# A change to a kernel

A Trainium2 kernel in raw Bass. Each change is traced through the code before it is run; then its result is given, and at the end why.

## The inputs

From the reference program:

~~~python
kernel_name = 'mk_dlrm_tower_d1_rec_r8_e1c05f'
~~~

The reference program's inputs, by name, type and shape:

~~~text
dense_ctx: float32 [2048, 16]
ids: int32 [2048, 40]
tbl_0: float32 [12500, 64]
tbl_1: float32 [1000, 64]
tbl_2: float32 [1250, 64]
tbl_3: float32 [1000, 64]
tbl_4: float32 [12500, 64]
tbl_5: float32 [12500, 64]
tbl_6: float32 [1250, 64]
tbl_7: float32 [1250, 64]
tbl_8: float32 [12500, 64]
tbl_9: float32 [1250, 64]
tbl_10: float32 [125000, 64]
tbl_11: float32 [125000, 64]
tbl_12: float32 [1000, 64]
tbl_13: float32 [12500, 64]
tbl_14: float32 [1250, 64]
tbl_15: float32 [12500, 64]
tbl_16: float32 [12500, 64]
tbl_17: float32 [12500, 64]
tbl_18: float32 [1000, 64]
tbl_19: float32 [12500, 64]
tbl_20: float32 [1250, 64]
tbl_21: float32 [12500, 64]
tbl_22: float32 [1250, 64]
tbl_23: float32 [1000, 64]
tbl_24: float32 [1000, 64]
tbl_25: float32 [12500, 64]
tbl_26: float32 [12500, 64]
tbl_27: float32 [12500, 64]
tbl_28: float32 [1000, 64]
tbl_29: float32 [1250, 64]
tbl_30: float32 [1000, 64]
tbl_31: float32 [1250, 64]
tbl_32: float32 [1000, 64]
tbl_33: float32 [12500, 64]
tbl_34: float32 [1250, 64]
tbl_35: float32 [1000, 64]
tbl_36: float32 [12500, 64]
tbl_37: float32 [1250, 64]
tbl_38: float32 [1250, 64]
tbl_39: float32 [1250, 64]
W_top1: float32 [796, 512]
b_top1: float32 [512]
W_top2: float32 [512, 256]
b_top2: float32 [256]
W_top3: float32 [256, 1]
L0_rec_param: float32 [64, 780, 64]
~~~

## The kernel

This version passes the check below.

~~~python
import numpy as np
import concourse.bass as bass
import concourse.mybir as mybir
FIELDS, E, BATCH, DENSE = 40, 64, 2048, 16
H1, H2 = 512, 256
P = 128
B = 512
CHUNKS = BATCH // B
ROWT = B // P
KP = FIELDS // 2
TILES = [(k, i) for k in range(KP) for i in range(2 * k + 1)]
NT = len(TILES)
NP = NT // 2
WT = 4
NW = NT // WT
ZT = 64
NZ = -(-NT // ZT)
LAST_ROWS_FREE = 8
G_SLOTS, Q_SLOTS, W_SLOTS, T_SLOTS, R_SLOTS = 10, 4, 5, 3, 6
W_ON_VECTOR = (1, 3)
W_ON_POOL = tuple(s for s in range(W_SLOTS) if s not in W_ON_VECTOR)
SUMS = 4
def pair_index(i, j):
    return i * FIELDS - i * (i + 1) // 2 + j - i - 1
def z_row(t, half):
    block, u = divmod(t, ZT)
    return block * P + 32 * (u % 4) + 2 * (u // 4) + half
EARLY_K = 4
EARLY_W = 4
def prep_at(k):
    return (k * k - 12) // 2
def low_at(k):
    return min(prep_at(k) + 1, k * k // 2)
def build(nc, dense_t, ids, tables, w_tiles, w1, b1, w2, b2, w3, y):
    from contextlib import ExitStack
    f32, f32r, i32 = mybir.dt.float32, mybir.dt.float32r, mybir.dt.int32
    ALU, ACT = mybir.AluOpType, mybir.ActivationFunctionType
    with ExitStack() as ctx:
        def sb(name, shape, dt=f32):
            return ctx.enter_context(nc.sbuf_tensor(name, shape, dt))
        def sem(name):
            return ctx.enter_context(nc.semaphore(name))
        ids_all = sb("ids_all", [P, BATCH // P, FIELDS], i32)
        ids_early = sb("ids_early", [P, ROWT, FIELDS // 2], i32)
        ids_late = sb("ids_late", [P, ROWT, FIELDS // 2], i32)
        rows = sb("rows", [P, G_SLOTS, ROWT, 2 * E])
        ident = sb("ident", [P, 8 + P])
        ones = sb("ones", [P, 62])
        q = sb("q", [P, Q_SLOTS, B])
        p = sb("p", [P, FIELDS - 1, B], f32r)
        w_raw = sb("w_raw", [P, W_SLOTS, WT * P])
        w_hi = sb("w_hi", [P, W_SLOTS, WT * P], f32r)
        w_lo = sb("w_lo", [P, W_SLOTS, WT * P], f32r)
        product = sb("product", [P, R_SLOTS, 2, B])
        z = sb("z", [P, NZ, B])
        h1 = product[:, 0:H1 // P // 2, :, :].rearrange("p s h b -> p (s h) b")
        dense_sb = sb("dense_sb", [DENSE, B])
        w1_sb = sb("w1_sb", [P, NZ, H1])
        w2_sb = sb("w2_sb", [P, H1 // P, H2])
        w3_sb = sb("w3_sb", [P, H2 // P])
        b1_sb = sb("b1_sb", [P, H1 // P])
        b2_sb = sb("b2_sb", [P, H2 // P])
        h2 = z[:, 0:H2 // P, :]
        y_sb = sb("y_sb", [1, B])
        t_ps = ctx.enter_context(nc.psum_tensor("t_ps", [P, T_SLOTS, 2, B], f32))
        z_ps = ctx.enter_context(nc.psum_tensor("z_ps", [P, B], f32))
        x_ps = ctx.enter_context(nc.psum_tensor("x_ps", [P, B], f32))
        ids_in = sem("ids_in")
        layers_in = sem("layers_in")
        dense_in = sem("dense_in")
        y_out = sem("y_out")
        ident_ready = sem("ident_ready")
        ones_ready = sem("ones_ready")
        ids_ready = sem("ids_ready")
        lookups_begun = sem("lookups_begun")
        raw_in = [sem(f"raw_in{s}") for s in range(W_SLOTS)]
        rows_in = [sem(f"rows_in{s}") for s in range(G_SLOTS)]
        x_ready = sem("x_ready")
        lo_vector = sem("lo_vector")
        lo_pool = sem("lo_pool")
        FREE_X, FREE_V, FREE_P, FREE_L = G_SLOTS, len(W_ON_VECTOR), len(W_ON_POOL), 2
        e_hi = sem("e_hi")
        e_ready = sem("e_ready")
        hi_ready = sem("hi_ready")
        t_ready = sem("t_ready")
        product_ready = sem("product_ready")
        summed = sem("summed")
        z_ready = sem("z_ready")
        layer_ps = sem("layer_ps")
        layer_sb = sem("layer_sb")
        PIECES = H1 // P + H2 // P + 1
        block = ctx.enter_context(nc.Block())
        def lo_of(g):
            turn, s = divmod(g, W_SLOTS)
            if s in W_ON_VECTOR:
                return lo_vector, len(W_ON_VECTOR) * KW, len(W_ON_VECTOR) * turn + W_ON_VECTOR.index(s), FREE_V
            return lo_pool, len(W_ON_POOL) * KW, len(W_ON_POOL) * turn + W_ON_POOL.index(s), FREE_P
        def layer_bank(piece):
            return t_ps[:, piece // 2 % T_SLOTS, piece % 2, :]
        KW = NW // W_SLOTS
        @block.sync
        def _(sp):
            sp.dma_start(ids_all[:], ids.rearrange("(t p) f -> p t f", p=P)).then_inc(ids_in, 16)
            def load_granules(c, j):
                for s in range(W_SLOTS):
                    free, _, n, _ = lo_of(s)
                    per_turn = len(W_ON_VECTOR) if s in W_ON_VECTOR else len(W_ON_POOL)
                    sp.wait_ge(free, c * (per_turn * KW) + j * per_turn + (n + 1))
                    col = j * (W_SLOTS * WT * P) + s * WT * P
                    for half in range(2):
                        sp.dma_start(w_raw[64 * half:64 * half + 64, s, :], w_tiles[:, bass.ds(col, WT * P)])\
                          .then_inc(raw_in[s], 16)
            load_granules(0, 0)
            sp.dma_start(w1_sb[:], w1).then_inc(layers_in, 16)
            sp.dma_start(b1_sb[:], b1).then_inc(layers_in, 16)
            sp.dma_start(w2_sb[:], w2).then_inc(layers_in, 16)
            sp.dma_start(b2_sb[:], b2).then_inc(layers_in, 16)
            sp.dma_start(w3_sb[:], w3).then_inc(layers_in, 16)
            with sp.Fori(1, KW) as j:
                load_granules(0, j)
            with sp.Fori(1, CHUNKS) as c:
                with sp.Fori(0, KW) as j:
                    load_granules(c, j)
        @block.gpsimd
        def _(pool):
            def copy_ids(c, late, nth):
                dst = ids_late if late else ids_early
                src = ids_all[:, bass.ds(c * ROWT, ROWT), (FIELDS // 2) * late:(FIELDS // 2) * (late + 1)]
                nc.gpsimd.tensor_copy(dst[:], src).then_inc(ids_ready, 1)
                pool.wait_ge(ids_ready, nth)
                pool.sem_inc(lookups_begun, 1)
            def lookup(c, k, m):
                t, h = divmod(m, 2)
                if m == 0:
                    pool.wait_ge(x_ready, c * KP + (k + 1))
                    pool.sem_inc(lookups_begun, 1)
                late, col = divmod(2 * k + h, FIELDS // 2)
                idx = (ids_late if late else ids_early)[:, t, col:col + 1]
                nc.gpsimd.indirect_dma_start(
                    rows[:, k % G_SLOTS, t, h * E:(h + 1) * E], None, tables[2 * k + h],
                    bass.IndirectOffsetOnAxis(idx, axis=0)).then_inc(rows_in[k % G_SLOTS], 16)
            def low_weights(c, g):
                s = g % W_SLOTS
                pool.wait_ge(hi_ready, c * NW + (g + 1))
                nc.gpsimd.tensor_tensor(w_lo[:, s, :], w_raw[:, s, :], w_hi[:, s, :].bitcast(f32),
                                        ALU.subtract).then_inc(lo_pool, 1)
            def chunk(c, first, last):
                for n in range(NP):
                    if n == 0 and not first:
                        copy_ids(c, 1, c * 2 + 2)
                    if n == NP // 2 and not last:
                        copy_ids(c + 1, 0, c * 2 + 3)
                    for k in range(KP):
                        for m in range(2 * ROWT):
                            if k >= KP // 2 or first:
                                at = (k - KP // 2) * 10 + m if not first else min(max(0, (k * k - 12) // 2 - 12), 9 * k)
                                if at == n:
                                    lookup(c, k, m)
                            if k < KP // 2 and not last and NP // 2 + 10 * k + m == n:
                                lookup(c + 1, k, m)
                    for g in range(NW):
                        if g % W_SLOTS in W_ON_POOL and max(0, 2 * g - 5) == n:
                            low_weights(c, g)
            pool.wait_ge(ids_in, 16)
            copy_ids(0, 0, 1)
            copy_ids(0, 1, 2)
            pool.sem_inc(lo_pool, FREE_P)
            nc.gpsimd.memset(ident[:], 0.0).then_inc(ident_ready, 1)
            pool.wait_ge(ident_ready, 1)
            nc.gpsimd.affine_select(out=ident[:], in_=ident[:], compare_op=ALU.not_equal, fill=1.0, base=8,
                                    pattern=[[-1, 8 + P]], channel_multiplier=1).then_inc(ident_ready, 1)
            pool.wait_ge(ident_ready, 2)
            chunk(0, True, False)
            with pool.Fori(1, CHUNKS - 1) as c:
                chunk(c, False, False)
            chunk(CHUNKS - 1, False, True)
        @block.scalar
        def _(act):
            def high_parts(c, k):
                act.wait_ge(x_ready, c * KP + (FREE_X + k + 1))
                if k >= Q_SLOTS:
                    act.wait_ge(product_ready, c * NP + (k - Q_SLOTS + 1) ** 2 // 2 + 1)
                x = x_ps[:, :]
                nc.scalar.copy(p[0:64, 2 * k, :], x[0:64, :])
                if 2 * k + 1 < FIELDS - 1:
                    nc.scalar.copy(p[64:128, 2 * k + 1, :], x[64:128, :])
                nc.scalar.copy(q[:, k % Q_SLOTS, :], x).then_inc(e_hi, 1)
            def high_weights(c, g):
                s = g % W_SLOTS
                if g >= W_SLOTS:
                    act.wait_ge(t_ready, c * NP + 2 * (g - W_SLOTS) + 2)
                act.wait_ge(raw_in[s], c * (32 * KW) + 32 * (g // W_SLOTS + 1))
                nc.scalar.copy(w_hi[:, s, :], w_raw[:, s, :]).then_inc(hi_ready, 1)
            def keep_z(c, block_):
                act.wait_ge(summed, c * NP + min((block_ + 1) * ZT // 2, NP))
                nc.scalar.copy(z[:, block_, :], z_ps[:, :]).then_inc(z_ready, 1)
            def chunk(c, last):
                act.dma_start(dense_sb[:], dense_t[:, bass.ds(c * B, B)]).then_inc(dense_in, 16)
                for n in range(NP):
                    for k in range(EARLY_K, KP):
                        if prep_at(k) == n:
                            high_parts(c, k)
                    for g in range(EARLY_W, NW):
                        if max(0, 2 * g - 6) == n:
                            high_weights(c, g)
                    for blk in range(NZ - 1):
                        if (blk + 1) * ZT // 2 + 1 == n:
                            keep_z(c, blk)
                keep_z(c, NZ - 1)
                if not last:
                    for g in range(EARLY_W):
                        high_weights(c + 1, g)
                act.wait_ge(layers_in, 80)
                for m in range(H1 // P):
                    if not last:
                        high_parts(c + 1, m)
                    act.wait_ge(layer_ps, c * PIECES + (m + 1))
                    nc.scalar.activation(h1[:, m, :], layer_bank(m), ACT.Relu, bias=b1_sb[:, m:m + 1])\
                      .then_inc(layer_sb, 1)
                for m in range(H2 // P):
                    act.wait_ge(layer_ps, c * PIECES + (H1 // P + m + 1))
                    nc.scalar.activation(h2[:, m, :], layer_bank(H1 // P + m), ACT.Relu, bias=b2_sb[:, m:m + 1])\
                      .then_inc(layer_sb, 1)
                act.wait_ge(layer_ps, c * PIECES + PIECES)
                nc.scalar.copy(y_sb[:], layer_bank(PIECES - 1)[0:1, :]).then_inc(layer_sb, 1)
                act.wait_ge(layer_sb, c * PIECES + (FREE_L + PIECES))
                act.dma_start(y[:, bass.ds(c * B, B)], y_sb[:]).then_inc(y_out, 16)
                act.wait_ge(y_out, c * 16 + 16)
            act.sem_inc(layer_sb, FREE_L)
            for g in range(EARLY_W):
                high_weights(0, g)
            for k in range(EARLY_K):
                high_parts(0, k)
            with act.Fori(0, CHUNKS - 1) as c:
                chunk(c, False)
            chunk(CHUNKS - 1, True)
        @block.vector
        def _(dve):
            def low_parts(c, k):
                dve.wait_ge(e_hi, c * KP + (k + 1))
                x = x_ps[:, :]
                last = nc.vector.tensor_tensor(p[64:128, 2 * k, :], x[0:64, :], p[0:64, 2 * k, :].bitcast(f32),
                                               ALU.subtract)
                if 2 * k + 1 < FIELDS - 1:
                    last = nc.vector.tensor_tensor(p[0:64, 2 * k + 1, :], x[64:128, :],
                                                   p[64:128, 2 * k + 1, :].bitcast(f32), ALU.subtract)
                last.then_inc(e_ready, 1)
            def low_weights(c, g):
                s = g % W_SLOTS
                dve.wait_ge(hi_ready, c * NW + (g + 1))
                nc.vector.tensor_tensor(w_lo[:, s, :], w_raw[:, s, :], w_hi[:, s, :].bitcast(f32),
                                        ALU.subtract).then_inc(lo_vector, 1)
            def products(c, n):
                k0, k1 = TILES[2 * n][0], TILES[2 * n + 1][0]
                if n >= R_SLOTS:
                    dve.wait_ge(summed, c * NP + (n - R_SLOTS + 1))
                dve.wait_ge(t_ready, c * NP + (n + 1))
                out, t = product[:, n % R_SLOTS, :, :], t_ps[:, n % T_SLOTS, :, :]
                if k0 == k1:
                    both = q[:, k0 % Q_SLOTS:k0 % Q_SLOTS + 1, :].to_broadcast([P, 2, B])
                    nc.vector.tensor_tensor(out, t, both, ALU.mult).then_inc(product_ready, 1)
                else:
                    nc.vector.tensor_tensor(out[:, 0, :], t[:, 0, :], q[:, k0 % Q_SLOTS, :], ALU.mult)
                    nc.vector.tensor_tensor(out[:, 1, :], t[:, 1, :], q[:, k1 % Q_SLOTS, :], ALU.mult)\
                      .then_inc(product_ready, 1)
            dve.sem_inc(lo_vector, FREE_V)
            nc.vector.memset(ones[:], 0.0).then_inc(ones_ready, 1)
            dve.wait_ge(ones_ready, 1)
            nc.vector.memset(ones[0:64, 30:31], 1.0).then_inc(ones_ready, 1)
            nc.vector.memset(ones[64:128, 31:32], 1.0).then_inc(ones_ready, 1)
            def chunk(c, last):
                for n in range(NP):
                    for k in range(EARLY_K, KP):
                        if low_at(k) == n:
                            low_parts(c, k)
                    for g in range(NW):
                        if g % W_SLOTS in W_ON_VECTOR and max(0, 2 * g - 5) == n:
                            low_weights(c, g)
                    products(c, n)
                if not last:
                    for k in range(EARLY_K):
                        low_parts(c + 1, k)
            for k in range(EARLY_K):
                low_parts(0, k)
            with dve.Fori(0, CHUNKS - 1) as c:
                chunk(c, False)
            chunk(CHUNKS - 1, True)
        @block.tensor
        def _(pe):
            def transpose_rows(c, k):
                if k >= 1:
                    pe.wait_ge(e_ready, c * KP + k)
                pe.wait_ge(rows_in[k % G_SLOTS],
                           c * (KP // G_SLOTS * 128) + 128 * (k // G_SLOTS + 1))
                for t in range(ROWT):
                    last = nc.tensor.transpose(x_ps[:, t * P:(t + 1) * P],
                                               rows[:, k % G_SLOTS, t, :], ident[:, 8:8 + P])
                last.then_inc(x_ready, 1)
            def multiply(c, n):
                g = 2 * n // WT
                if 2 * n % WT == 0:
                    done, per_chunk, nth, start = lo_of(g)
                    pe.wait_ge(done, c * per_chunk + (start + nth + 1))
                if n >= T_SLOTS:
                    pe.wait_ge(product_ready, c * NP + (n - T_SLOTS + 1))
                for h in range(2):
                    k, i = TILES[2 * n + h]
                    if i == 0:
                        pe.wait_ge(e_ready, c * KP + (k + 1))
                    w = slice((2 * n + h) % WT * P, ((2 * n + h) % WT + 1) * P)
                    nc.tensor.matmul(t_ps[:, n % T_SLOTS, h, :], w_lo[:, g % W_SLOTS, w], p[:, i, :],
                                     start=True, stop=False)
                    last = nc.tensor.matmul(t_ps[:, n % T_SLOTS, h, :], w_hi[:, g % W_SLOTS, w], p[:, i, :],
                                            start=False, stop=True)
                last.then_inc(t_ready, 1)
            def sum_features(c, n):
                if 2 * n == (NZ - 1) * ZT:
                    pe.wait_ge(dense_in, c * 16 + 16)
                pe.wait_ge(product_ready, c * NP + (n + 1))
                for h in range(2):
                    blk, u = divmod(2 * n + h, ZT)
                    group, s = u % 4, u // 4
                    if u == 0 and blk >= 1:
                        pe.wait_ge(z_ready, c * NZ + blk)
                    last_of_group = min(ZT, NT - blk * ZT) // 4 - 1
                    last = nc.tensor.matmul(z_ps[32 * group:32 * group + 32, :],
                                            ones[:, 30 - 2 * s:62 - 2 * s], product[:, n % R_SLOTS, h, :],
                                            start=(s == 0), stop=(s == last_of_group))
                    if blk == NZ - 1 and u == 0:
                        nc.tensor.matmul(z_ps[0:32, :], ident[0:DENSE, 0:32], dense_sb[:, :],
                                         start=False, stop=False)
                last.then_inc(summed, 1)
            def layer(c, first_piece, pieces, weights, x, kt, early):
                for m in range(pieces):
                    piece = first_piece + m
                    if early:
                        transpose_rows(c + 1, m)
                    for j in range(kt):
                        last = nc.tensor.matmul(layer_bank(piece), weights[:, j, m * P:(m + 1) * P],
                                                x[:, j, :], start=(j == 0), stop=(j == kt - 1))
                    last.then_inc(layer_ps, 1)
            pe.sem_inc(x_ready, FREE_X)
            pe.wait_ge(ident_ready, 2)
            pe.wait_ge(ones_ready, 3)
            def chunk(c, last):
                pe.wait_ge(layer_sb, c * PIECES + FREE_L)
                for n in range(NP):
                    for k in range(EARLY_K, KP):
                        if prep_at(k) == n:
                            transpose_rows(c, k)
                    multiply(c, n)
                    if n % SUMS == 0 and n > 0:
                        for s in range(n - SUMS, n):
                            sum_features(c, s)
                for n in range(NP - SUMS, NP):
                    sum_features(c, n)
                pe.wait_ge(layers_in, 80)
                pe.wait_ge(z_ready, c * NZ + NZ)
                layer(c, 0, H1 // P, w1_sb, z, NZ, not last)
                pe.wait_ge(layer_sb, c * PIECES + (FREE_L + H1 // P))
                layer(c, H1 // P, H2 // P, w2_sb, h1, H1 // P, False)
                pe.wait_ge(layer_sb, c * PIECES + (FREE_L + PIECES - 1))
                for j in range(H2 // P):
                    mm = nc.tensor.matmul(layer_bank(PIECES - 1)[0:1, :], w3_sb[:, j:j + 1], h2[:, j, :],
                                          start=(j == 0), stop=(j == H2 // P - 1))
                mm.then_inc(layer_ps, 1)
            for k in range(EARLY_K):
                transpose_rows(0, k)
            with pe.Fori(0, CHUNKS - 1) as c:
                chunk(c, False)
            chunk(CHUNKS - 1, True)
def kernel(**inputs):
    import concourse.bacc as bacc
    from concourse.bass_utils import run_bass_kernel_spmd
    a = {n: np.asarray(v) for n, v in inputs.items()}
    param = a["L0_rec_param"]
    w_tiles = np.zeros((E, NT, 2, E), param.dtype)
    w1 = np.zeros((NZ * P, H1), a["W_top1"].dtype)
    for t, (k, i) in enumerate(TILES):
        for half in range(2):
            if i < 2 * k + half:
                w_tiles[:, t, half] = param[:, pair_index(i, 2 * k + half)].T
                w1[z_row(t, half)] = a["W_top1"][pair_index(i, 2 * k + half)]
    at = (NZ - 1) * P + LAST_ROWS_FREE
    w1[at:at + DENSE] = a["W_top1"][FIELDS * (FIELDS - 1) // 2:]
    def by_partition(x):
        return np.ascontiguousarray(x.reshape(-1, P, x.shape[-1]).transpose(1, 0, 2))
    arrays = {
        "dense_t": np.ascontiguousarray(a["dense_ctx"].T),
        "ids": np.ascontiguousarray(a["ids"]),
        "w_tiles": w_tiles.reshape(E, NT * P),
        "w1": by_partition(w1),
        "b1": np.ascontiguousarray(a["b_top1"].reshape(-1, P).T),
        "w2": by_partition(a["W_top2"]),
        "b2": np.ascontiguousarray(a["b_top2"].reshape(-1, P).T),
        "w3": np.ascontiguousarray(a["W_top3"].reshape(-1, P).T),
    }
    for f in range(FIELDS):
        arrays[f"tbl_{f}"] = np.ascontiguousarray(a[f"tbl_{f}"])
    nc = bacc.Bacc("TRN2", target_bir_lowering=False, num_devices=1)
    d = {n: nc.dram_tensor(n, v.shape, mybir.dt.from_np(v.dtype), kind="ExternalInput").ap()
         for n, v in arrays.items()}
    y = nc.dram_tensor("y", (1, BATCH), mybir.dt.float32, kind="ExternalOutput").ap()
    build(nc, d["dense_t"], d["ids"], [d[f"tbl_{f}"] for f in range(FIELDS)], d["w_tiles"],
          d["w1"], d["b1"], d["w2"], d["b2"], d["w3"], y)
    r = run_bass_kernel_spmd(nc, [arrays], core_ids=[0])
    return r.results[0]["y"].reshape(BATCH, 1)
~~~

## The check

Each version is built for the chip and then run in the instruction-level simulator with its race detector on. The run must end, and the outputs must be finite and agree with the reference within bounds. A version can fail by a data race, a semaphore race, a deadlock, NaN or inf, wrong values, a read of memory that it has not written, or a refusal by the build. The simulator fills memory that was never written with NaN and refuses most reads of bytes that still belong to an earlier tile. The race detector takes semaphore waits and drains, with what follows from them, as order. Queue order serves between TensorE's matmuls and transposes, except in the row-tile case below; on another engine it does not order a compute instruction's write after an earlier compute instruction's read, whatever the distance. It also counts as data races, when nothing orders them, two engines on one PSUM bank and 32-partition quadrant, reads included; two matmuls from different row tiles of one tiling mode into one bank and quadrant; and two Pool instructions in which different Q7 cores both read or both write the same 16 partitions, the cores being counted from each operand's start partition. A wait on an engine's compute instruction covers its earlier compute instructions. Most reads of SBUF or PSUM bytes last written under another tensor's name are refused, padding included.

## Change 1, to the kernel above

~~~diff
--- before.py
+++ after.py
@@ -17,9 +17,10 @@
 NZ = -(-NT // ZT)
 LAST_ROWS_FREE = 8
 G_SLOTS, Q_SLOTS, W_SLOTS, T_SLOTS, R_SLOTS = 10, 4, 5, 3, 6
-W_ON_VECTOR = (1, 3)
+W_ON_VECTOR = (3,)
 W_ON_POOL = tuple(s for s in range(W_SLOTS) if s not in W_ON_VECTOR)
 SUMS = 4
+LAG = 1
 def pair_index(i, j):
     return i * FIELDS - i * (i + 1) // 2 + j - i - 1
 def z_row(t, half):
@@ -144,6 +145,10 @@
                 pool.wait_ge(hi_ready, c * NW + (g + 1))
                 nc.gpsimd.tensor_tensor(w_lo[:, s, :], w_raw[:, s, :], w_hi[:, s, :].bitcast(f32),
                                         ALU.subtract).then_inc(lo_pool, 1)
+            def lookup_at(k, m, first):
+                if first:
+                    return 0 if k < 4 else min(max(k * k // 2 - 12, 4 * k - 15), 11 * k // 2)
+                return (k - KP // 2) * 10 + m if k >= KP // 2 else -1
             def chunk(c, first, last):
                 for n in range(NP):
                     if n == 0 and not first:
@@ -152,15 +157,17 @@
                         copy_ids(c + 1, 0, c * 2 + 3)
                     for k in range(KP):
                         for m in range(2 * ROWT):
-                            if k >= KP // 2 or first:
-                                at = (k - KP // 2) * 10 + m if not first else min(max(0, (k * k - 12) // 2 - 12), 9 * k)
-                                if at == n:
-                                    lookup(c, k, m)
+                            if lookup_at(k, m, first) == n:
+                                lookup(c, k, m)
+                        if first and n == 0 and k < 2:
+                            for g in FIRST_LOWS[k]:
+                                low_weights(c, g)
                             if k < KP // 2 and not last and NP // 2 + 10 * k + m == n:
                                 lookup(c + 1, k, m)
                     for g in range(NW):
-                        if g % W_SLOTS in W_ON_POOL and max(0, 2 * g - 5) == n:
+                        if g % W_SLOTS in W_ON_POOL and max(0, 2 * g - 5) == n and not (first and g < 3):
                             low_weights(c, g)
+            FIRST_LOWS = [[g for g in gs if g in W_ON_POOL] for gs in ((0,), (1, 2))]
             pool.wait_ge(ids_in, 16)
             copy_ids(0, 0, 1)
             copy_ids(0, 1, 2)
@@ -204,7 +211,7 @@
                         if max(0, 2 * g - 6) == n:
                             high_weights(c, g)
                     for blk in range(NZ - 1):
-                        if (blk + 1) * ZT // 2 + 1 == n:
+                        if (blk + 1) * ZT // 2 + LAG == n:
                             keep_z(c, blk)
                 keep_z(c, NZ - 1)
                 if not last:
@@ -349,10 +356,10 @@
                         if prep_at(k) == n:
                             transpose_rows(c, k)
                     multiply(c, n)
-                    if n % SUMS == 0 and n > 0:
-                        for s in range(n - SUMS, n):
+                    if (n - LAG + 1) % SUMS == 0 and n - LAG + 1 >= SUMS:
+                        for s in range(n - LAG + 1 - SUMS, n - LAG + 1):
                             sum_features(c, s)
-                for n in range(NP - SUMS, NP):
+                for n in range((NP - LAG) // SUMS * SUMS, NP):
                     sum_features(c, n)
                 pe.wait_ge(layers_in, 80)
                 pe.wait_ge(z_ready, c * NZ + NZ)
~~~

### Trace

1. The diff, hunk by hunk.
- Constants: `W_ON_VECTOR` goes from `(1, 3)` to `(3,)`, so `W_ON_POOL` becomes (0, 1, 2, 4). This touches `lo_vector`, `lo_pool` and the `w_lo` writers. `LAG = 1` is new.
- `lookup_at(k, m, first)` is new and sets when Pool issues each `lookup(c, k, m)` (`rows`, `rows_in`, `x_ready`, `ids_early`, `ids_late`); the lookups for the next chunk, `lookup(c + 1, k, m)`, keep their own condition.
- The body of Pool's `chunk`: the lookup condition changes, a `FIRST_LOWS` block is inserted, and granules below 3 are skipped in the ordinary place when `first`.
- `FIRST_LOWS` is defined after `chunk` and before its calls.
- ACT: `keep_z` is placed with `LAG`.
- PE: the `sum_features` batches and the tail range use `LAG`.

2. Sizes: NT = 400, NP = 200, NW = 100, KW = 20, KP = 20, CHUNKS = 4. With the new split, FREE_P = 4 and FREE_V = 1. `lo_of` gives 80 increments per chunk on `lo_pool` and 20 on `lo_vector`. Sync waits for `c*80 + j*4 + n + 1` on Pool slots. At c = 0, j = 0 that is 1 to 4, met by `pool.sem_inc(lo_pool, FREE_P)`. At j = 1, slot 0 asks for 5, which is the first low part (g = 0). For g = 99, s = 4 and turn 19, so PE waits for 4 + 79 + 1 = 84, the last increment. Slot 3 on `lo_vector` asks for j + 1, starting from 1. The counts agree.

3. Are the Pool low parts in slot order? Slot 1 now belongs to Pool. `FIRST_LOWS` filters `((0,), (1, 2))` by membership in `W_ON_POOL`, giving [[0], [1, 2]]. With `first` and n = 0, Pool issues lookup k=0, low 0, lookup k=1, low 1, low 2, then lookups 2 and 3. Granule 4 follows at n = 3. `not (first and g < 3)` prevents repeats. The order 0, 1, 2, 4 matches `nth`. The name is resolved at call time, after its assignment. `tensor_tensor` on Pool reads and writes SBUF only, so the operands are legal.

4. Can those early low parts block chunk 0? low 0 waits `hi_ready >= 1`. ACT issues `high_weights(0, 0..3)` before its first `high_parts`, waiting only on `raw_in`, which follows the free counts of step 2. No lookup is needed, so they proceed.

5. Chunk 0 lookups under the new schedule: k = 0..3 at n = 0, k = 4 at 1, k = 5 at 5, k = 6 at 9, k = 7 at 13, k = 8 at 20, k = 9 at 28, k = 10 at 38, k = 18 at 99, k = 19 at 104. PE transposes at `prep_at`: k = 4 at 2, 5 at 6, 6 at 12, 9 at 34, 10 at 44. Each lookup is early enough. Lookup 10 waits `x_ready >= 11`, which is 10 free plus transpose 0. Lookup 19 waits 20, transpose 9. Chunk 0 lookups do not cycle.

6. Lookup 19 comes after `copy_ids(1, 0, 3)` at n = 100. Does that copy overwrite `ids_early` under a running lookup k = 9? The last `x_ready` wait before it is lookup 18's, for 19, covering only transpose 8. Pool has also run low g = 52 at n = 99, whose `hi_ready` wait reaches 53. ACT's `high_weights(0, 52)` waited `t_ready` 2*47 + 2 = 96, so PE's multiply n = 95 is complete. That comes after transpose 9 (n = 34), which waited on `rows_in[9]`. The copy is ordered.

7. ACT's placement `(blk + 1) * ZT // 2 + LAG` equals the old `+ 1`. In PE the condition becomes n % 4 == 0 and n >= 4, summing n-4..n-1. The tail starts at 199 // 4 * 4 = 196. Both sequences are identical to the passing code.

8. The statement issuing lookups for the next chunk deserves its indentation count. `for k` is at 20 spaces, `for m` at 24, `if lookup_at(...)` at 28. The inserted `if first and n == 0 and k < 2:` is at 24, so it ends the `for m` loop; its `for g in FIRST_LOWS[k]:` is at 28. The unchanged line `if k < KP // 2 and not last and NP // 2 + 10 * k + m == n:` is still at 28. Which block owns it? It now belongs to the inserted `if`, after the `for g` loop, rather than to `for m`.

9. Does it ever fire? It is evaluated only with n = 0 and k of 0 or 1, with m left at 7. The tested sum is 100 + 7 = 107 or 117, never 0. So `lookup(c + 1, k, m)` is never issued. Does `lookup_at` cover those fields instead? For `first` False and k < 10 it returns -1, which no n in range(200) equals. Therefore chunks 1 to 3 get no lookups for k = 0..9.

10. The removed lookups also carried `x_ready` waits. Could `copy_ids(1, 1, 4)` overwrite `ids_late` under lookup k = 19 of chunk 0? Low g = 99 at n = 193 waits for hi 99, whose `t_ready` wait is 190. PE's multiply 189 follows transpose 19 at n = 174, which waited for those rows. No race arises here.

11. Following the missing increments: in `layer(0, 0, ..., early=True)`, PE runs `transpose_rows(1, 0)`. It waits `rows_in[0] >= 1*256 + 128*1 = 384`. Slot 0 received k = 0 (8 × 16 = 128) and k = 10 (128) in chunk 0, total 256. Only k = 0 of chunk 1 was meant to bring 384.

12. Can a later Pool instruction fill it? Chunk 1 begins with `copy_ids(1, 1, 4)`, then `lookup(1, 10, 0)` at n = 0, since (10 - 10)*10 + 0 = 0. It waits `x_ready >= 20 + 11 = 31`. Chunk 0 left 10 + 20 = 30. The 31st increment is exactly transpose(1, 0), on which PE is stopped. Pool waits for PE and PE waits for Pool. No other engine increments either semaphore. ACT then stops in `high_parts(1, 0)` on `x_ready` 31, and Vector on `e_hi` 21.

13. Weighing: low-part ownership, early copies and summation order all close. The next-chunk lookups were swallowed by the inserted block. The resulting wait cycle is met at the end of chunk 0, on every schedule, before chunk 1 can produce results. No NaN or wrong value is consumed first, because the semaphore wait stops the transpose. The forecast is a deadlock.

Verdict before the run: it deadlocks (chance of passing: 2 in 100).

### Result

The version deadlocked.

~~~text
DeadlockException: Deadlock detected!
simulate(): machine quiescent with 45 timeline(s) still parked — deadlock:
  core 0 I-2702: parked on SemWait { wait: SyncWait { sync_type: semaphore, id: 123, ant_name: Some("x_ready"), wait_mode: sem_ge_reg, wait_value: None, wait_reg: Some("Activation_tmp_2699") }, receive_overhead_ns: 8 }
  core 0 I-4363: parked on SemWait { wait: SyncWait { sync_type: semaphore, id: 126, ant_name: Some("e_hi"), wait_mode: sem_ge_reg, wait_value: None, wait_reg: Some("DVE_tmp_4360") }, receive_overhead_ns: 7 }
  core 0 I-7571: parked on SemWait { wait: SyncWait { sync_type: semaphore, id: 113, ant_name: Some("rows_in0"), wait_mode: sem_ge_reg, wait_value: None, wait_reg: Some("PE_tmp_7568") }, receive_overhead_ns: 29 }
[cut]
~~~

## Trying a fix

Steps 8, 9, 11 and 12 already found this fault. The printed lines match them: `rows_in0` is waited on by PE, `x_ready` by Activation and `e_hi` by DVE. The values are in registers, and the message is cut before any Pool line. The repair must return `lookup(c + 1, k, m)` to the `m` loop.

~~~diff
--- before.py
+++ after.py
@@ -160,9 +160,9 @@
                             if lookup_at(k, m, first) == n:
                                 lookup(c, k, m)
+                            if k < KP // 2 and not last and NP // 2 + 10 * k + m == n:
+                                lookup(c + 1, k, m)
                         if first and n == 0 and k < 2:
                             for g in FIRST_LOWS[k]:
                                 low_weights(c, g)
-                            if k < KP // 2 and not last and NP // 2 + 10 * k + m == n:
-                                lookup(c + 1, k, m)
                     for g in range(NW):
                         if g % W_SLOTS in W_ON_POOL and max(0, 2 * g - 5) == n and not (first and g < 3):
~~~

The next chunk's lookups are issued again at n = 100 to 197, so `rows_in[0]` reaches 384. Lookup (1, 0) waits for `x_ready` 21, transpose 10 at n = 44; lookup (1, 9) waits for 30, transpose 19 at n = 174. Both precede Pool's place. The new risk is lookup 19 at n = 104, amid the lookups of (1, 0), but their slots and id tensors differ. The early low parts keep their order, so a pass is likely. Chance of passing: 93 in 100.

The patched version passed the check.

The run confirms that the counts close in all four chunks and that the outputs agree in the simulator; the patched version was not run on a chip. The patch cures the fault by issuing the next chunk's lookups again. The lookups bring back their own `x_ready` waits; the patch adds no wait that the kernel before change 1 lacked, and gives up no part of the change. The new split, `FIRST_LOWS`, `lookup_at` and `LAG` passed together, and no run tested any of them alone.

## Why change 1 failed

The rule comes from the code's own counts: a `wait_ge` whose missing increments can be issued only behind a wait that needs the waiter never passes. Before the change, the two lines that issue `lookup(c + 1, k, m)` stood under `for m`, so each chunk but the last issued the next chunk's lookups for k = 0..9 from n = 100 on. That fed the early transposes ahead of the `x_ready` wait of `lookup(c + 1, 10, 0)`, which needs the first of them. A chip would hang by the same counts (not run).

The trace in hindsight. The forecast of a deadlock was right. Steps 8 and 9 decided it by finding the owner of the unchanged `if`; steps 11 and 12 gave the cycle. All of these hold. The pass of the patched version, which keeps the new Pool and Vector split, `FIRST_LOWS`, `lookup_at` and `LAG`, agrees with steps 2 to 7 in the simulator. No second fault showed.

To carry over. When a block is inserted inside nested loops that unroll a schedule, check which block now owns each unchanged line after it, and count whether every call that feeds a semaphore is still issued, and not behind a wait that needs its waiter.
